# A change to a kernel

A Trainium2 kernel in Tile. Each change is traced through the code before it is run; then its result is given, and at the end why.

## The inputs

From the reference program:

~~~python
kernel_name = 'mk_conv_attn_hybrid_d4_conv_nhwc128_369ff0'
~~~

The reference program's inputs, by name, type and shape:

~~~text
x: float32 [4, 64, 64, 128]
L0_conv_w_in: float32 [128, 512]
L0_conv_conv_w: float32 [3, 3, 1, 256]
L0_conv_conv_b: float32 [256]
L0_conv_w_xproj: float32 [256, 40]
L0_conv_w_dt: float32 [8, 256]
L0_conv_b_dt: float32 [256]
L0_conv_A_log: float32 [256, 16]
L0_conv_D_param: float32 [256]
L0_conv_ln_w: float32 [256]
L0_conv_ln_b: float32 [256]
L0_conv_w_out: float32 [256, 128]
L1_conv_Wf: float32 [128, 128]
L1_conv_bf: float32 [128]
L1_conv_Wi: float32 [128, 128]
L1_conv_bi: float32 [128]
L1_conv_Wd: float32 [128, 128]
L1_conv_bd: float32 [128]
L1_conv_A_real: float32 [64, 7, 7]
L1_conv_A_imag: float32 [64, 7, 7]
L1_conv_B_real: float32 [64, 7, 7]
L1_conv_B_imag: float32 [64, 7, 7]
L2_attn_rotation_params: float32 [16384]
L2_attn_entangle_params: float32 [16384]
L2_attn_Wq: float32 [128, 128]
L2_attn_Wk: float32 [128, 128]
L2_attn_Wv: float32 [128, 128]
L2_ffn_gate_w: float32 [64, 128]
L2_ffn_gate_b: float32 [64]
L2_ffn_weight1: float32 [64, 129, 512]
L2_ffn_weight2: float32 [64, 513, 128]
L3_attn_w_down: float32 [16, 128]
L3_attn_b_down: float32 [16]
L3_attn_in_proj_w: float32 [48, 16]
L3_attn_in_proj_b: float32 [48]
L3_attn_out_proj_w: float32 [16, 16]
L3_attn_out_proj_b: float32 [16]
L3_attn_w_up: float32 [128, 16]
L3_attn_b_up: float32 [128]
L3_attn_gate: float32 [1]
L3_attn_ln_gamma: float32 [128]
L3_attn_ln_beta: float32 [128]
L3_ffn_router_w: float32 [128, 8]
L3_ffn_router_b: float32 [8]
L3_ffn_expert_w: float32 [8, 128, 128]
L3_ffn_expert_b: float32 [8, 128]
~~~

## The kernel

This version passes the check below. Parts that the changes do not touch are left out, as marked.

~~~python
from contextlib import ExitStack
import concourse.bass as bass
from concourse import mybir
from concourse.masks import make_identity
F32 = mybir.dt.float32
U32 = mybir.dt.uint32
AF = mybir.ActivationFunctionType
ALU = mybir.AluOpType
AX = mybir.AxisListType
PSUM = bass.MemoryType.PSUM
DRAM = bass.MemoryType.DRAM
P = 128
B = 4
HW = 64
S = HW * HW
NT = S // P
D = 128
BLK = 512
NBLK = S // BLK
DI = 256
NST = 16
RANK = 8
TC = 64
NCHUNK = S // TC
NH0 = NST // 2
QC = 4
CG = 32
PADW = HW + 2
C = 64
KS = 7
STEPS = 16
UT = 8
E2 = 64
H2 = 512
EG = 4
DK = 16
NH = 4
HD = 4
WIN = 144
STRIDE = 72
HALF = 72
NW = (S - WIN) // STRIDE + 1
COVER = (NW - 1) * STRIDE + WIN
GW = 3
E3 = 8
def tl(pool, shape, tag, dtype=F32, bufs=None):
    return pool.tile(shape, dtype, name=tag, tag=tag, bufs=bufs)
class Common:
    def __init__(self, ctx, tc, cst):
        self.tc, self.nc = tc, tc.nc
        nc = tc.nc
        pool = ctx.enter_context(tc.tile_pool(name="common", bufs=1))
        self.pool = pool
        self.ident = tl(pool, [P, P], "ident")
        make_identity(nc, self.ident)
        self.gmat = tl(pool, [P, P], "gmat")
        nc.sync.dma_start(self.gmat, cst["gmat"])
        self.ones = tl(pool, [P, P], "ones")
        nc.vector.memset(self.ones, 1.0)
        self.eps5 = tl(pool, [P, 1], "eps5")
        nc.vector.memset(self.eps5, 1e-5)
        self.tiny = tl(pool, [P, 1], "tiny")
        nc.vector.memset(self.tiny, 1e-8)
    def rsqrt(self, out, var, tmp):
        nc = self.nc
        nc.scalar.activation(tmp, var, AF.Sqrt, bias=self.eps5[:, 0:1])
        nc.vector.reciprocal(out, tmp)
    def load_transposed(self, dst, src, pool, pp, tag, cols=P):
        nc = self.nc
        rows = src.shape[0]
        w = tl(pool, [P, P], "lt_in")
        nc.sync.dma_start(w[0:rows, 0:cols], src)
        ps = tl(pp, [P, BLK], tag)
        nc.tensor.transpose(ps[0:cols, 0:rows], w[0:rows, 0:cols], self.ident[0:rows, 0:rows])
        nc.vector.tensor_copy(dst, ps[0:cols, 0:rows])
    def transpose4(self, dst, src, pp, tag, act):
        nc = self.nc
        ps = tl(pp, [P, BLK], tag)
        for i in range(4):
            nc.tensor.transpose(ps[:, i * P : (i + 1) * P], src[:, i, :], self.ident)
        if act:
            nc.scalar.copy(dst, ps)
        else:
            nc.vector.tensor_copy(dst, ps)
    def group_norm(self, xT, stats, pool, pp, tag):
# ... lines 86 to 117 left out
            )
def softplus(nc, out, x, u, w):
    nc.scalar.activation(u, u, AF.Exp, scale=-1.0)
    nc.vector.tensor_scalar(w, u, 1.0, None, ALU.add)
    nc.vector.scalar_tensor_tensor(u, w, 1.0, u, ALU.subtract, ALU.subtract)
    nc.scalar.activation(w, w, AF.Ln)
    nc.vector.scalar_tensor_tensor(out, x, 0.0, u, ALU.max, ALU.subtract)
    nc.vector.tensor_tensor(out, out, w, ALU.add)
def layer0(cm, x, W, x1, also, kept):
    tc, nc = cm.tc, cm.nc
    wl = kept.enter_context(tc.tile_pool(name="l0k", bufs=1))
    dr = kept.enter_context(tc.tile_pool(name="l0dram", bufs=2, space=DRAM))
    with ExitStack() as ctx:
        ctx.enter_context(nc.allow_non_contiguous_dma(reason="parameters laid over partitions"))
        wp = ctx.enter_context(tc.tile_pool(name="l0w", bufs=1))
        big = ctx.enter_context(tc.tile_pool(name="l0big", bufs=3))
        tmp = ctx.enter_context(tc.tile_pool(name="l0t", bufs=10))
        t4 = ctx.enter_context(tc.tile_pool(name="l0t4", bufs=4))
        yb = ctx.enter_context(tc.tile_pool(name="l0y", bufs=2))
        p2 = ctx.enter_context(tc.tile_pool(name="l0p2", bufs=2))
        db = ctx.enter_context(tc.tile_pool(name="l0db", bufs=3, space=PSUM))
        pp = ctx.enter_context(tc.tile_pool(name="l0pp", bufs=1, space=PSUM))
        w_in = tl(wp, [P, 4 * P], "w_in")
        nc.sync.dma_start(w_in, W["w_in"])
        w_xp = tl(wp, [P, 2, RANK + 2 * NST], "w_xp")
        nc.sync.dma_start(w_xp, W["w_xproj"].rearrange("(h p) o -> p h o", p=P))
        w_dt = tl(wp, [RANK, DI], "w_dt")
        nc.sync.dma_start(w_dt, W["w_dt"])
        w_out = tl(wl, [P, 2, D], "w_out")
        nc.sync.dma_start(w_out, W["w_out"].rearrange("(h p) o -> p h o", p=P))
        vec = tl(wl, [P, 5, 2], "vec")
        for i, name in enumerate(("conv_b", "b_dt", "D_param", "ln_w", "ln_b")):
            nc.sync.dma_start(vec[:, i, :], W[name].rearrange("(h p) -> p h", p=P))
        A = tl(wp, [P, 2, 2, NH0], "A")
        for p in range(2):
            nc.sync.dma_start(
                A[p * TC : (p + 1) * TC].rearrange("p h g n -> p (h g) n"),
                W["A_log"][:, p * NH0 : (p + 1) * NH0].rearrange("(g d) n -> d g n", d=TC),
            )
        nc.scalar.activation(A, A, AF.Exp)
        nc.vector.tensor_scalar(A, A, -1.0, None, ALU.mult)
        d4 = tl(wp, [P, 2], "d4")
        nc.vector.tensor_scalar(d4, vec[:, 2, :], 4.0, None, ALU.mult)
        avg = tl(wl, [P, P], "avg")
        nc.vector.memset(avg, 1.0 / DI)
        mask = tl(wp, [P, TC], "mask")
        nc.vector.tensor_copy(mask[0:TC, :], cm.ident[0:TC, 0:TC])
        nc.vector.tensor_copy(mask[TC:P, :], cm.ident[TC:P, TC:P][:, ::-1])
        flip = tl(wp, [P, P], "flip")
        nc.vector.memset(flip, 0.0)
        for p in range(2):
            half = slice(p * TC, (p + 1) * TC)
            nc.vector.tensor_copy(flip[half, half], cm.ident[half, half][:, ::-1])
        both = tl(wp, [P, TC], "both")
        nc.vector.tensor_copy(both[0:TC, :], cm.ident[0:TC, 0:TC])
        nc.vector.tensor_copy(both[TC:P, :], cm.ident[TC:P, TC:P])
        cdiag = tl(wp, [3 * CG, 8, 3, CG], "cdiag")
        three = tl(wp, [3 * CG, CG], "three")
        cw = tl(wp, [3 * CG, 3, 8], "cw")
        for dy in range(3):
            rows = slice(dy * CG, (dy + 1) * CG)
            nc.vector.tensor_copy(three[rows], cm.ident[rows, rows])
            for dx in range(3):
                nc.sync.dma_start(
                    cw[rows, dx, :], W["conv_w"][dy, dx, 0].rearrange("(g p) -> p g", p=CG)
                )
        for g in range(8):
            for dx in range(3):
                nc.scalar.activation(
                    cdiag[:, g, dx, :], three, AF.Copy, scale=cw[:, dx, g : g + 1]
                )
        dA = []
        for i in range(2):
            t = tl(wp, [P, QC, 2, NH0, TC], f"dA{i}")
            for c in range(QC):
                nc.vector.memset(t[:, c, :, :, 0:1], 0.0)
            dA.append(t)
        yp = tl(pp, [P, 2, 2, TC], "yp")
        BT = tl(wp, [P, NCHUNK, NST], "BT")
        xc_d = tl(dr, [8, CG, PADW * PADW + 2], "xc_d", bufs=1)
        padded = []
        for i in range(2):
            t = tl(wp, [P, 8, PADW], f"padded{i}")
            nc.vector.memset(t, 0.0)
            padded.append(t)
        for h in range(2):
            frame = xc_d[4 * h : 4 * h + 4].rearrange("g p s -> (g p) s")
            line = padded[h].rearrange("p r w -> p (r w)")
            nc.sync.dma_start(frame[:, 0:PADW], line[:, 0:PADW])
            nc.sync.dma_start(frame[:, (PADW - 1) * PADW :], line[:, 0 : PADW + 2])
        dg_d = tl(dr, [NCHUNK, P, NST * TC], "dg_d", bufs=1)
        img = {}
        def begin(b):
            img[b] = {
                "zs": tl(dr, [P, 2, S], "zs"),
                "dl": tl(dr, [2, P, S], "dl_d"),
                "ct": tl(dr, [NCHUNK, NST, TC], "ct_d"),
                "xT": tl(dr, [2, S, P], "xT_d"),
                "dT": tl(dr, [2, NCHUNK, 2, TC, P], "dT_d"),
                "y0": tl(dr, [P, 2, S], "y0_d"),
                "yr": tl(dr, [P, 2, S], "yr_d"),
            }
        def tokens(b, k, pool=tmp):
            xb = tl(pool, [P, 4, D], "t2k")
            nc.sync.dma_start(
                xb, x[b, k * BLK : (k + 1) * BLK, :].rearrange("(t p) c -> p t c", p=P)
            )
            return xb
        def turned(ps, src):
            for i in range(4):
                nc.tensor.transpose(ps[:, i * P : (i + 1) * P], src[:, i, :], cm.ident)
        def front(b, bank):
            begin(b)
            stats = tl(p2, [P, NBLK, 6], "gn_st", bufs=1)
            xb = tokens(b, 0)
            for k in range(NBLK):
                ps = bank()
                turned(ps, xb)
                nc.vector.bn_stats(stats[:, k, :], ps)
                xb = tokens(b, (k + 1) % NBLK)
                yield
            mv = tl(p2, [P, 2], "gn_mv", bufs=1)
            nc.vector.bn_aggr(mv, stats)
            yield
            pm = bank()
            nc.tensor.matmul(pm[:, 0:1], lhsT=cm.gmat, rhs=mv[:, 0:1], start=True, stop=True)
            gm = tl(p2, [P, 4], "gn_s", bufs=1)
            nc.vector.tensor_copy(gm[:, 0:1], pm[:, 0:1])
            dv = tl(p2, [P, 2], "gn_d", bufs=1)
            nc.vector.tensor_tensor(dv[:, 0:1], mv[:, 0:1], gm[:, 0:1], ALU.subtract)
            nc.vector.scalar_tensor_tensor(
                dv[:, 1:2], dv[:, 0:1], dv[:, 0:1], mv[:, 1:2], ALU.mult, ALU.add
            )
            yield
            pv = bank()
            nc.tensor.matmul(pv[:, 0:1], lhsT=cm.gmat, rhs=dv[:, 1:2], start=True, stop=True)
# ... lines 254 to 259 left out
            for k in range(NBLK):
                cols = slice(k * BLK, (k + 1) * BLK)
                ps = bank()
                turned(ps, xb)
# ... lines 264 to 270 left out
                for i in (2, 3, 0, 1):
# ... lines 272 to 275 left out
                    if i > 1:
                        t = tl(tmp, [P, BLK], "t2k")
                        nc.scalar.activation(t, ps, AF.Silu)
                        nc.sync.dma_start(img[b]["zs"][:, i - 2, cols], t)
                    else:
                        nc.scalar.copy(
                            padded[i][:, :, 1 : HW + 1], ps.rearrange("p (r w) -> p r w", w=HW)
# ... lines 283 to 289 left out
        def shifted(i, pool, tag):
            k, h = divmod(i, 2)
            x3 = [tl(pool, [3 * CG, 2, 8 * PADW], tag) for _ in range(2)]
            for dy in range(3):
                s0 = (8 * k + dy) * PADW
                for i in range(2):
                    nc.sync.dma_start(
                        x3[i][dy * CG : (dy + 1) * CG],
                        xc_d[4 * h + 2 * i : 4 * h + 2 * i + 2, :, s0 : s0 + 8 * PADW]
                        .rearrange("g p s -> p g s"),
                    )
            return x3
        def middle(b, bank, pool, tag, ahead):
            ready = [shifted(i, pool, tag) for i in range(ahead)]
            for k in range(NBLK):
                cols = slice(k * BLK, (k + 1) * BLK)
                xa = []
                for h in range(2):
# ... lines 308 to 328 left out
                    for i in range(4):
                        nc.tensor.transpose(
                            ps[:, i * P : (i + 1) * P], xa[h][:, i * P : (i + 1) * P], cm.ident
                        )
                    t = tl(tmp, [P, 4, P], "t2k")
# ... lines 334 to 338 left out
                ps = bank()
                n = RANK + 2 * NST
                for h in range(2):
                    nc.tensor.matmul(
# ... lines 343 to 350 left out
                nc.sync.dma_start(
                    img[b]["ct"][8 * k : 8 * k + 8].rearrange("c n t -> n c t"),
                    xd[RANK + NST : n, :].rearrange("n (c t) -> n c t", t=TC),
                )
                yield
                ps = bank()
                pb = ps[:, 0 : 8 * NST].rearrange("p (c n) -> p c n", n=NST)
                for c in range(8):
                    for j in range(2):
                        nc.tensor.matmul(
                            pb[j * TC : (j + 1) * TC, c, :],
                            lhsT=xr[0:n, c, :] if j else xd[0:n, c * TC : (c + 1) * TC],
                            rhs=cm.ident[0:n, RANK : RANK + NST], start=True, stop=True,
                        )
                nc.vector.tensor_copy(BT[:, 8 * k : 8 * k + 8, :], pb)
# ... lines 366 to 391 left out
                for h in range(2):
                    t = None
                    for j in range(2):
                        ps = bank()
                        if j == 0:
                            for i in range(4):
                                nc.tensor.transpose(
                                    ps[:, i * P : (i + 1) * P], rs[h][:, i * P : (i + 1) * P],
                                    cm.ident,
                                )
                        else:
                            nc.tensor.matmul(
                                ps, lhsT=flip, rhs=t.rearrange("p t c -> p (t c)"),
# ... lines 405 to 414 left out
        def back(b, bank, tmp=tmp, t4=t4):
            def fetched(k, *names):
                ts = [tl(t4, [P, 2, BLK], "t4k") for _ in names]
                for t, name in zip(ts, names):
                    nc.sync.dma_start(t, img[b][name][:, :, k * BLK : (k + 1) * BLK])
                return ts
            (y0,) = fetched(0, "y0")
            yield
            for k in range(NBLK):
                cols = slice(k * BLK, (k + 1) * BLK)
                xr = tokens(b, k, tmp)
                y, zl = fetched(k, "yr", "zs")
# ... lines 427 to 475 left out
        def place(I):
            u, c = divmod(I, NCHUNK)
            return divmod(u, 2) + (c,)
        def views(t, c):
            return (
                t[:, c * TC : (c + 1) * TC],
                t[:, c::TC],
                t[:, S - (c + 1) * TC : S - c * TC],
                t[:, TC - 1 - c :: TC],
            )
        def load(q):
            b, h, c = place(q * QC)
            cols = slice(c * TC, (c + QC) * TC)
            dp = tl(p2, [P, 2, QC, TC], "dp")
            for p in range(2):
                nc.sync.dma_start(
                    dp[p * TC : (p + 1) * TC].rearrange("p g c t -> p g (c t)"),
                    img[b]["dl"][h, :, cols].rearrange("(g d) t -> d g t", d=TC),
                )
            return {"dp": dp, "dA": dA[q % 2], "h": h}
        def begun(w):
            h, dp = w["h"], w["dp"]
            a0 = tl(p2, [P, QC, 2, NH0], "a0")
            for g in range(2):
                nc.gpsimd.tensor_tensor(
                    a0[:, :, g, :], A[:, h, g, :].unsqueeze(1).to_broadcast([P, QC, NH0]),
                    dp[:, g, :, 0:1].to_broadcast([P, QC, NH0]), ALU.mult,
                )
            w["a0"] = a0
        def decay(w, part):
            for gn in range(4 * part, 4 * part + 4):
                g, n = divmod(gn, NH0)
                nc.scalar.activation(
                    w["dA"][:, :, g, n, 1:], w["dp"][:, g, :, 1:],
                    AF.Exp, scale=A[:, w["h"], g, n : n + 1],
                )
        def fetch(I):
            b, h, c = place(I)
            ct = tl(p2, [P, NH0, TC], "ct", bufs=4)
            for p in range(2):
                nc.sync.dma_start(
                    ct[p * TC : (p + 1) * TC].rearrange("p n t -> p (n t)"),
                    img[b]["ct"][c, p * NH0 : (p + 1) * NH0, :].rearrange("n t -> (n t)")
                    .unsqueeze(0).to_broadcast([TC, NH0 * TC]),
                )
            xo = tl(p2, [P, 2, P], "xo", bufs=3)
            dt = tl(p2, [P, P], "dt", bufs=3)
            nc.sync.dma_start(dt, img[b]["dT"][h, c].rearrange("j r c -> (j r) c"))
            xT = img[b]["xT"][h]
            rows = (
                slice(c * TC, (c + 1) * TC), slice(c, S, TC),
                slice(S - (c + 1) * TC, S - c * TC), slice(TC - 1 - c, S, TC),
            )
            for j in range(2):
                for kp in range(2):
                    nc.sync.dma_start(
                        xo[j * TC : (j + 1) * TC, kp, :], xT[rows[2 * j + kp], :]
                    )
            dg = tl(p2, [P, NST, TC], "dg", bufs=3)
            if h:
                nc.sync.dma_start(dg, dg_d[c].rearrange("p (n t) -> p n t", t=TC))
            inp[I] = {"ct": ct, "xo": xo, "dg": dg, "dt": dt}
        def first(w):
            nc.scalar.activation(w["a0"], w["a0"], AF.Exp)
        def start(I):
            b, h, c = place(I)
            return {"c": c, "h": h, "w": quads[I // QC], **inp.pop(I)}
        def diagonal(q):
            if q["h"]:
                return
            for n in range(NST):
                nc.scalar.activation(
                    q["dg"][:, n, :], mask, AF.Copy, scale=BT[:, q["c"], n : n + 1]
                )
            nc.sync.dma_start(dg_d[q["c"]], q["dg"].rearrange("p n t -> p (n t)"))
        def inputs(q):
            q["du"] = tl(p2, [P, 2, P], "du")
            nc.vector.tensor_tensor(
                q["du"], q["xo"], q["dt"].unsqueeze(1).to_broadcast([P, 2, P]), ALU.mult
            )
        def products(q, kp):
            bs = [tl(db, [P, 2 * NH0, TC], "db") for _ in range(2)]
            for g in range(2):
                for j in range(2):
                    half = slice(j * TC, (j + 1) * TC)
                    for p in range(2):
                        nc.tensor.matmul(
                            bs[j][p * TC : (p + 1) * TC, g * NH0 : (g + 1) * NH0, :],
                            lhsT=q["du"][half, kp, g * TC : (g + 1) * TC],
                            rhs=q["dg"][half, p * NH0 : (p + 1) * NH0, :],
                            start=True, stop=True,
                        )
            return bs
        def scan(I, q, kp, bs, st, old, new):
            c = q["c"]
            us = slice(2 * kp, 2 * kp + 2)
            for j in range(2):
                u = 2 * kp + j
                if c:
                    nc.vector.tensor_tensor(
                        bs[j][:, :, 0], bs[j][:, :, 0], old[:, u, :], ALU.add
                    )
                nc.vector.tensor_tensor_scan(
                    st[:, u].rearrange("p n t -> p (n t)"),
                    q["w"]["dA"][:, c % QC].rearrange("p g n t -> p (g n t)"),
                    bs[j].rearrange("p n t -> p (n t)"),
                    0.0, ALU.mult, ALU.add,
                )
            if c + 1 < NCHUNK:
                nc.gpsimd.tensor_tensor(
                    new[:, us, :], st[:, us, :, TC - 1],
                    quads[(I + 1) // QC]["a0"][:, (c + 1) % QC]
                    .rearrange("p g n -> p (g n)").unsqueeze(1)
                    .to_broadcast([P, 2, 2 * NH0]),
                    ALU.mult,
                )
            sv = st[:, us].rearrange("p j (g n) t -> p (j g) (n t)", g=2)
            nc.gpsimd.tensor_tensor(
                sv, sv,
                q["ct"].rearrange("p n t -> p (n t)").unsqueeze(1)
                .to_broadcast([P, 4, NH0 * TC]),
                ALU.mult,
            )
        def total(I, part):
            b, h, c = place(I)
            st = states[I]
            if part == 0:
                if c % 8 == 0:
                    for i in range(2):
                        ys[i] = tl(yb, [P, 8 * TC], f"yr{i}")
                if c % (NCHUNK // 2) == 0:
                    ys[2] = tl(yb, [P, HW, TC], "yc")
            for n in range(4 * part, 4 * part + 4):
                for p in range(2):
                    nc.tensor.matmul(
                        yp[p * TC : (p + 1) * TC], lhsT=both,
                        rhs=st[:, :, p * NH0 + n, :], start=(n == 0), stop=(n == NH0 - 1),
                    )
            if part == 0:
                return
            r = c % 8
# ... lines 617 to 620 left out
            for j in range(2):
                for kp in range(2):
                    yj = yp[:, kp, j, :]
                    nc.scalar.copy(vs[2 * j + kp], yj[:, ::-1] if j else yj)
            del states[I]
            if r == 7:
                for i, r0 in enumerate((c - 7, NCHUNK - 1 - c)):
                    to = img[b]["yr"][:, h, r0 * TC : (r0 + 8) * TC]
                    if c < NCHUNK // 2:
                        nc.sync.dma_start(to, ys[i])
                    else:
                        nc.gpsimd.dma_start(to, ys[i], accum_op=ALU.add)
            if c % (NCHUNK // 2) == NCHUNK // 2 - 1:
                for r in range(2):
                    rows = slice(r * S // 2, (r + 1) * S // 2)
                    nc.gpsimd.dma_start(
                        img[b]["y0"][:, h, rows],
                        ys[2].rearrange("p r w -> p (r w)")[:, rows], accum_op=ALU.add,
                    )
        def turn_bank():
            return tl(db, [P, BLK], "db")
        def own_bank():
            return tl(pp, [P, BLK], "bg")
        def run(*gens):
            for g in gens:
                yield from g
        for _ in run(front(0, turn_bank), middle(0, turn_bank, t4, "t4k", 2)):
            pass
        N = 2 * B * NCHUNK
        states, quads, inp, ys = {}, {0: load(0), 1: load(1)}, {}, [None] * 3
        carry = None
        begun(quads[0])
        first(quads[0])
        for part in range(4):
            decay(quads[0], part)
        fetch(0)
        fetch(1)
        nxt = start(0)
        diagonal(nxt)
        inputs(nxt)
        beside, clock = None, [0]
        def wait(I):
            while clock[0] < I:
                yield
        engines = {mybir.EngineType.PE, mybir.EngineType.Activation, mybir.EngineType.DVE}
        with tc.manual_schedule(engines=engines):
            for I in range(N):
                b, h, c = place(I)
                clock[0] = I
                if h == 0 and c == 5:
                    gens = [back(b - 1, own_bank) if b else also(
                        padded[0][:, 0:4, 1 : HW + 1], tmp, t4, own_bank
                    )]
                    if b + 1 < B:
                        gens += [
                            front(b + 1, own_bank), wait(I - c + NCHUNK),
                            middle(b + 1, own_bank, t4, "t4k", 2),
                        ]
                    beside = run(*gens)
                if h and c == NCHUNK - QC - 1:
                    for _ in beside:
                        pass
                now, nxt = nxt, None
                if c % QC == QC - 1 and I + QC + 1 < N:
                    quads[I // QC + 2] = load(I // QC + 2)
                if c % QC == 0:
                    quads.pop(I // QC - 1, None)
                w = quads.get(I // QC + 1)
                if I + 2 < N:
                    fetch(I + 2)
                st = tl(big, [P, 4, 2 * NH0, TC], "big")
                states[I] = st
                new = tl(p2, [P, 4, 2 * NH0], "cy")
                if I + 1 < N:
                    nxt = start(I + 1)
                    diagonal(nxt)
                bs = products(now, 0)
                scan(I, now, 0, bs, st, carry, new)
                if I > 1:
                    total(I - 2, 0)
                if beside:
                    next(beside, None)
                if w:
                    if c % QC == 1:
# ... lines 705 to 707 left out
                    decay(w, c % QC)
                bs = products(now, 1)
                if nxt:
                    inputs(nxt)
                scan(I, now, 1, bs, st, carry, new)
                if beside:
                    next(beside, None)
                if I > 1:
                    total(I - 2, 1)
                if beside and h == 0 and c % 4 == 2:
                    next(beside, None)
                carry = new
            for I in range(N - 2, N):
                for part in range(2):
                    total(I, part)
        return lambda bank, tmp, t4: back(B - 1, bank, tmp, t4)
def spectra(cm, W, cst, sp_d, kern, tmp, t4, bank):
# ... lines 725 to 739 left out
    def table(k):
        dft = tl(tmp, [P, BLK], "t2k")
        nc.sync.dma_start(dft, cst["dft"][:, k * BLK : (k + 1) * BLK])
        return dft
    dft = table(0)
    tiny = cm.tiny[:, 0:1]
    for k in range(NBLK):
# ... lines 747 to 776 left out
        nc.vector.tensor_tensor(w[:, 0], w[:, 3], w[:, 0], ALU.mult)
        u, half = divmod(k, 2)
        tok = slice(4 * half, 4 * half + 4)
        nc.sync.dma_start(sp_d[:, u, 0:4, tok].rearrange("p a t c -> p a (t c)"), pl)
        nc.sync.dma_start(sp_d[:, u, 4, tok].rearrange("p t c -> p (t c)"), w[:, 0])
        yield
def recurrence_and_attention(cm, x1, W, V, G, sp_d, x2, xh_d, lg_d, last):
    tc, nc = cm.tc, cm.nc
    with ExitStack() as ctx:
        ctx.enter_context(nc.allow_non_contiguous_dma(reason="parameters laid over partitions"))
        wp = ctx.enter_context(tc.tile_pool(name="rw", bufs=1))
        wcat = tl(wp, [P, 3, P], "wcat")
        bcat = tl(wp, [P, 3, P], "bcat")
        for i, name in enumerate(("f", "i", "d")):
            nc.sync.dma_start(wcat[:, i, :], W["W" + name])
            nc.sync.dma_start(bcat[:, i, :], W["b" + name].unsqueeze(0).to_broadcast([P, P]))
        nc.vector.tensor_scalar(bcat[:, 0, :], bcat[:, 0, :], 2.0, None, ALU.add)
        wq = tl(wp, [P, P], "wq")
        wk = tl(wp, [P, P], "wk")
# ... lines 796 to 804 left out
        with tc.tile_pool(name="rwp", bufs=2) as lp, tc.tile_pool(
            name="rwps", bufs=2, space=PSUM
        ) as pp:
            foldT = tl(lp, [P, P], "foldT", bufs=1)
            neg = tl(lp, [1, P], "neg", bufs=1)
            nc.vector.memset(neg, -1.0)
            nc.vector.tensor_copy(foldT, cm.ident)
            nc.sync.dma_start(foldT[P - 1 : P, 0 : P - 1], neg[:, 0 : P - 1])
            nc.vector.memset(foldT[:, P - 1 : P], 0.0)
            def product(dst, lhsT, rhs):
                ps = tl(pp, [P, BLK], "mm")
                nc.tensor.matmul(ps[:, 0:P], lhsT=lhsT, rhs=rhs, start=True, stop=True)
                nc.vector.tensor_copy(dst, ps[:, 0:P])
# ... lines 818 to 820 left out
            ):
                a, b, c = [tl(lp, [P, P], f"lw{i}") for i in range(3)]
                cm.load_transposed(a, V[pre].rearrange("(d e) -> d e", e=D), lp, pp, "mm")
                cm.load_transposed(b, V[name], lp, pp, "mm")
                product(c, a, b)
                product(dst, foldT, c)
# ... lines 827 to 830 left out
            b = tl(lp, [P, P], "lw1")
            cm.load_transposed(b, V["Wv"], lp, pp, "mm")
            product(wv[:, 0:D], foldT, b)
            nc.vector.tensor_copy(wv[:, D : D + 1], cm.ident[:, P - 1 : P])
            cm.load_transposed(gwT, G["gate_w"], lp, pp, "mm")
        bp = ctx.enter_context(tc.tile_pool(name="rb", bufs=2))
        up = ctx.enter_context(tc.tile_pool(name="ru", bufs=1))
        p2 = ctx.enter_context(tc.tile_pool(name="r2", bufs=2))
        ep = ctx.enter_context(tc.tile_pool(name="re", bufs=3))
        qk = ctx.enter_context(tc.tile_pool(name="rqk", bufs=4, space=PSUM))
        avp = ctx.enter_context(tc.tile_pool(name="rav", bufs=2, space=PSUM))
        bg = ctx.enter_context(tc.tile_pool(name="rbg", bufs=1, space=PSUM))
        dr = ctx.enter_context(tc.tile_pool(name="rdram", bufs=2, space=DRAM))
        img = {}
        def free_bank():
            return tl(qk, [P, BLK], "qk")
        def own_bank():
            return tl(bg, [P, BLK], "bg")
        def block_bank():
            return tl(bg, [P, BLK], "blk")
        def rows(a, b, k):
            return a[b, k * BLK : (k + 1) * BLK, :].rearrange("(t p) c -> p t c", p=P)
        def turned(ps, src):
            for i in range(4):
                nc.tensor.transpose(ps[:, i * P : (i + 1) * P], src[:, i, :], cm.ident)
        def inverse_root(out, var):
            nc.vector.tensor_scalar(out, var, 1e-5, None, ALU.add)
            nc.gpsimd.tensor_tensor(
                out, out, qrow[:, P - 1 : P].to_broadcast([P, out.shape[1]]), ALU.pow
            )
        def query(b, k, bank):
            cols = slice(k * BLK, (k + 1) * BLK)
            ps = bank()
            xT = img[b]["xT"][:, cols]
# ... lines 865 to 876 left out
        def prepare(b, bank):
            me = img[b] = {
                "x": tl(bp, [P, NT, D], "x"), "xT": tl(bp, [P, S], "xT"),
                "nk": tl(bp, [P, NT], "nk"), "t": tl(dr, [1, S, D], "t"), "a": {},
            }
            stats = tl(up, [P, NBLK, 6], "gn_st")
# ... lines 883 to 915 left out
            for i in range(2):
                nc.vector.tensor_scalar(
                    both[:, i, :], cm.ident, gm[:, 2 + i : 3 + i], None, ALU.mult
                )
            yield
# ... lines 921 to 932 left out
        def unit(b, u, bank, gm, both):
            me = img[b]
            us = slice(u * UT, (u + 1) * UT)
            sh = [P, UT, 2, C]
            xt = tl(p2, [P, UT, D], "xt")
# ... lines 938 to 965 left out
            def fl(a):
                return a.rearrange("p t r c -> p (t r c)")
            def fh(a):
                return a.rearrange("p t c -> p (t c)")
            def rc(a):
                return a.rearrange("p t (r c) -> p t r c", c=C)
            fg, ig, h = [rc(z[:, i]) for i in range(3)]
            xn, t1, t2 = [tl(up, sh, n) for n in ("xn", "t1", "t2")]
            def tt(out, a, b, op):
                nc.vector.tensor_tensor(out, a, b, op)
                return out
# ... lines 977 to 983 left out
            yield
            nc.vector.tensor_scalar(fl(t2), fl(t1), 1.0, None, ALU.add)
            yield
            yield
# ... lines 988 to 1000 left out
            def both2(a):
                return a.unsqueeze(2).to_broadcast(sh)
# ... lines 1003 to 1017 left out
            yield
            def half(tag):
                return tl(up, [P, UT, C], tag)
            def stt(out, a, x, b, op0, op1):
                nc.vector.scalar_tensor_tensor(fh(out), fh(a), x, fh(b), op0, op1)
                return out
            def square(out, a):
                nc.scalar.activation(fh(out), fh(a), AF.Square)
                return out
            fr, fi = fg[:, :, 0, :], fg[:, :, 1, :]
            de = tt(half("de"), fr, fi, ALU.mult)
            tt(de, de, n2, ALU.mult)
            yield
            tr = tt(half("tr"), fr, fi, ALU.add)
            tt(tr, tr, ar, ALU.mult)
            yield
            trq = square(half("trq"), tr)
            deq = square(half("deq"), de)
            b1 = stt(half("b1"), tr, 1.0, de, ALU.add, ALU.mult)
            yield
            tt(t1, inp, both2(ar), ALU.mult)
# ... lines 1039 to 1042 left out
            yield
            tr2 = stt(half("tr2"), de, -2.0, trq, ALU.mult, ALU.add)
            tr2q = square(half("tr2q"), tr2)
            de4 = square(half("de4"), deq)
            yield
            p1 = stt(trq, tr, 1.0, trq, ALU.add, ALU.add)
# ... lines 1049 to 1055 left out
            tr4q = square(deq, tr4)
            pm = tt(half("pm"), tr, tr2, ALU.mult)
            yield
            qm = tt(tr2, tr2, de, ALU.add)
# ... lines 1060 to 1075 left out
            yield
            bs = tt(tr, tr, be, ALU.mult)
            tt(bs, bs, al, ALU.subtract)
            yield
            tt(bs, bs, p1, ALU.mult)
            stt(be, b1, 1.0, be, ALU.subtract, ALU.mult)
            yield
            tt(bs, bs, be, ALU.subtract)
            yield
            tt(t1, t1, fg, ALU.mult)
# ... lines 1086 to 1088 left out
            yield
            tt(t1, t1, both2(bs), ALU.mult)
            yield
            tt(inp, inp, xt.rearrange("p t (r c) -> p t r c", c=C), ALU.add)
# ... lines 1093 to 1121 left out
            for i in range(2):
                k = 2 * u + i
                cols = slice(k * BLK, (k + 1) * BLK)
                ps = bank()
                turned(ps, x[:, 4 * k : 4 * k + 4, :])
# ... lines 1127 to 1131 left out
                for j in range(4):
                    tok = slice(j * P, (j + 1) * P)
                    nc.tensor.matmul(
                        ps[:, tok], lhsT=me["xT"][:, cols][:, tok], rhs=wk, start=True, stop=True
# ... lines 1136 to 1144 left out
                yield
            nc.vector.tensor_scalar(me["nk"][:, us], me["nk"][:, us], -1.0, None, ALU.mult)
            yield
        def finish(b, k):
# ... lines 1149 to 1172 left out
        def gate(b, k):
# ... lines 1174 to 1198 left out
            yield
            half = slice(b % 2 * E2, (b % 2 + 1) * E2)
            ps = block_bank()
            nc.tensor.matmul(ps[half, :], lhsT=gwT, rhs=xhT, start=True, stop=True)
            lg = tl(p3, [P, BLK], "lg")
            nc.scalar.activation(lg[half, :], ps[half, :], AF.Identity, bias=gb[half, :])
            nc.sync.dma_start(lg_d[half, b // 2, k * BLK : (k + 1) * BLK], lg[half, :])
            yield
        with ExitStack() as l0:
            tmp = l0.enter_context(tc.tile_pool(name="rl2k", bufs=5))
            t4 = l0.enter_context(tc.tile_pool(name="rl4k", bufs=4))
            turn = [0]
            def either_bank():
                turn[0] += 1
                return own_bank() if turn[0] % 2 else block_bank()
            rest = last(either_bank, tmp, t4)
            for i, _ in enumerate(prepare(0, free_bank)):
                if i % 2:
                    next(rest, None)
            for _ in rest:
                pass
        p3 = ctx.enter_context(tc.tile_pool(name="r3", bufs=2))
        NP = NT // 2
        seq = [(b, k, p) for b in range(B) for k in range(NBLK) for p in range(NP)]
        avs, res, es, done = {}, {}, {}, {}
        own, side = None, iter(())
        def scores(g):
            b, k, p = seq[g]
# ... lines 1227 to 1239 left out
        def steps(*gens):
            for s in gens:
                yield from s
        engines = {mybir.EngineType.PE, mybir.EngineType.Activation, mybir.EngineType.DVE}
        with tc.manual_schedule(engines=engines):
            scores(0)
# ... lines 1246 to 1248 left out
            for g, (b, k, p) in enumerate(seq):
                if k == 0 and p == 0:
                    own = prepare(b + 1, own_bank) if b + 1 < B else iter(())
                if p == 0:
                    for _ in side:
# ... lines 1254 to 1269 left out
                if g + 2 < len(seq):
                    scores(g + 2)
                next(own, None)
                if g + 2 < len(seq):
                    nc.scalar.activation(es[g + 2], es[g + 2], AF.Exp)
                next(own, None)
                e = es.pop(g)
                for j in range(2):
# ... lines 1278 to 1282 left out
                    if j == 0 or p % 2:
                        next(own, None)
                next(side, None)
            for _ in steps(finish(*seq[-1][0:2]), gate(*seq[-1][0:2])):
                pass
def experts(cm, W, xa, xh_d, lg_d, x2):
    tc, nc = cm.tc, cm.nc
    NC2 = H2 // P
    with ExitStack() as ctx:
        ctx.enter_context(nc.allow_non_contiguous_dma(reason="small rows"))
        wl = ctx.enter_context(tc.tile_pool(name="xwl", bufs=5))
        wp = ctx.enter_context(tc.tile_pool(name="xw", bufs=1))
        mm = ctx.enter_context(tc.tile_pool(name="xmm", bufs=6, space=PSUM))
        acc = ctx.enter_context(tc.tile_pool(name="xacc", bufs=2, space=PSUM))
        dr = ctx.enter_context(tc.tile_pool(name="xdram", bufs=1, space=DRAM))
# ... lines 1298 to 1319 left out
        AHEAD = 5
# ... lines 1321 to 1323 left out
        with tc.tile_pool(name="xb", bufs=1) as bp, tc.tile_pool(name="x2", bufs=2) as p2:
            for pr in range(2):
# ... lines 1326 to 1331 left out
                nc.vector.reciprocal(sm[:, 2:3], sm[:, 1:2])
                nc.vector.tensor_scalar(lg, lg, sm[:, 2:3], None, ALU.mult)
                top = tl(p2, [P, 8], "top")
                nc.vector.max(top, lg)
# ... lines 1336 to 1339 left out
                for k in range(NBLK):
# ... lines 1341 to 1349 left out
                    cm.transpose4(
                        wT.rearrange("p a c -> p (a c)"),
                        lg[:, k * BLK : (k + 1) * BLK].rearrange("p (a c) -> p a c", c=P),
                        mm, "mm", act=True,
                    )
                    for j in range(4):
                        for i in range(2):
                            half = slice(i * E2, (i + 1) * E2)
                            nc.tensor.matmul(
                                po[half, 0:D], lhsT=wT[:, j, half], rhs=xs[i][:, j, :],
                                start=(4 * k + j == 0), stop=(4 * k + j == NT - 1),
                            )
                pe = tl(p2, [P, D], "pe")
                nc.scalar.copy(pe, po[:, 0:D])
                ps = tl(mm, [P, BLK], "mm")
                nc.tensor.transpose(ps[:, 0:P], pe, cm.ident)
                nc.vector.tensor_copy(
                    pooled[:, :, 2 * pr : 2 * pr + 2],
                    ps[:, 0:P].rearrange("p (i e) -> p e i", e=E2),
                )
        oe_d = tl(dr, [B, E2, D], "oe_d")
        oute = tl(wp, [P, 2, D], "oute")
        with tc.tile_pool(name="xh", bufs=3) as hp:
            for e0 in range(0, E2, EG):
                w1, w2, b1 = ready.pop(0)
                ph = tl(mm, [P, H2], "mm")
                for j in range(EG):
                    nc.tensor.matmul(
# ... lines 1378 to 1384 left out
                hT = tl(hp, [P, NC2, P], "hT")
                cm.transpose4(hT.rearrange("p c h -> p (c h)"), hh, mm, "mm", act=False)
                po = tl(acc, [P, BLK], "acc")
                for c in range(NC2):
                    for j in range(EG):
                        col = slice(32 * j, 32 * j + 32)
                        nc.tensor.matmul(
                            po[col, 0:D], lhsT=hT[:, c, col], rhs=w2[:, j, c, :],
# ... lines 1393 to 1405 left out
        with tc.tile_pool(name="xt", bufs=6) as tp:
            for b in range(B):
                half = slice((b % 2) * E2, (b % 2 + 1) * E2)
                for k in range(NBLK):
                    t = tl(tp, [P, 4, D], "t")
                    nc.sync.dma_start(
                        t, xa[b, k * BLK : (k + 1) * BLK, :].rearrange("(t p) c -> p t c", p=P)
                    )
                    ps = tl(mm, [P, 4, D], "mm")
                    for i in range(4):
                        tok = slice((4 * k + i) * P, (4 * k + i + 1) * P)
                        nc.tensor.matmul(
                            ps[:, i, :], lhsT=wt[half, b // 2, tok], rhs=oute[half, b // 2, :],
                            start=True, stop=True,
                        )
# ... lines 1421 to 1424 left out
def layer3(cm, W, M, cst, x2, out):
    tc, nc = cm.tc, cm.nc
    R = DK + 1
    G = 4
    NM = (NW + G - 1) // G
    QC = 96
    QN = 2 * WIN // QC
    with ExitStack() as ctx:
        ctx.enter_context(nc.allow_non_contiguous_dma(reason="parameters laid over partitions"))
        wp = ctx.enter_context(tc.tile_pool(name="cw", bufs=1))
        bp = ctx.enter_context(tc.tile_pool(name="cb", bufs=1))
        p2 = ctx.enter_context(tc.tile_pool(name="c2", bufs=2))
        tp = ctx.enter_context(tc.tile_pool(name="ct", bufs=2))
        qp = ctx.enter_context(tc.tile_pool(name="cq", bufs=2))
        ep = ctx.enter_context(tc.tile_pool(name="ce", bufs=10))
        sp = ctx.enter_context(tc.tile_pool(name="cs", bufs=2, space=PSUM))
        pp = ctx.enter_context(tc.tile_pool(name="cp", bufs=2, space=PSUM))
        op = ctx.enter_context(tc.tile_pool(name="co", bufs=1, space=PSUM))
        xp = ctx.enter_context(tc.tile_pool(name="cx", bufs=1, space=PSUM))
        dr = ctx.enter_context(tc.tile_pool(name="cdram", bufs=2, space=DRAM))
        wdT = tl(wp, [P, DK], "wdT")
        cm.load_transposed(wdT, W["w_down"], p2, pp, "mm")
        bdn = tl(wp, [P, DK], "bdn")
        nc.sync.dma_start(bdn, W["b_down"].unsqueeze(0).to_broadcast([P, DK]))
# ... lines 1449 to 1455 left out
        wuT = tl(wp, [DK, D], "wuT")
        cm.load_transposed(wuT, W["w_up"], p2, pp, "mm", cols=DK)
        wo = tl(wp, [DK, R], "wo")
        nc.sync.dma_start(wo[:, 0:DK], W["out_proj_w"])
# ... lines 1460 to 1466 left out
        SQ = S // 4
        at = tl(wp, [P, SQ], "at")
# ... lines 1469 to 1523 left out
        def own_bank():
            return tl(xp, [P, BLK], "x")
        def shared_bank():
            return tl(pp, [P, BLK], "mm")
        def free_bank():
            return tl(sp, [P, 2, BLK], "s")[:, 0, :]
        def rows(a, b, k):
            return a[b, k * BLK : (k + 1) * BLK, :].rearrange("(t p) c -> p t c", p=P)
        def block(a, b, k, tag="tin"):
            t = tl(tp, [P, 4, D], tag)
            nc.sync.dma_start(t, rows(a, b, k))
            return t
# ... lines 1536 to 1551 left out
        def normalise(dst, src, rs):
            for i in range(4):
                nc.scalar.activation(
                    dst[:, i, :], src[:, i, :], AF.Identity,
                    bias=rs[:, 1, i : i + 1], scale=rs[:, 0, i : i + 1],
                )
        def turned4(ps, src):
            for i in range(4):
                nc.tensor.transpose(ps[:, i * P : (i + 1) * P], src[:, i, :], cm.ident)
# ... lines 1561 to 1615 left out
                def three():
                    return bank()[:, 0 : GW * WIN].rearrange("p (m q) -> p m q", q=WIN)
# ... lines 1618 to 1819 left out
        NB = NBLK // 2
        NTH = NT // 2
        def chosen(b, bank):
            me = img[b]
            for half in range(2):
                yield from some(me["t"], b, NB * half, bank)
# ... lines 1826 to 1933 left out
        AHEAD = 4
        LAST = B * NM
        light, heavy = [], []
        def step(todo):
            while todo:
                try:
                    next(todo[0])
                    return
                except StopIteration:
                    todo.pop(0)
        def passed(b, bank):
            yield from back(b, bank)
            if b + 1 < B:
                heavy.append(chosen(b, own_bank))
        def last():
            for half in range(2):
                while img[B - 1].get("done", 0) < NB * (half + 1):
                    yield
                yield from some(img[B - 1]["t"], B - 1, NB * half, free_bank)
# ... lines 1953 to 1995 left out
def hybrid_kernel(tc, I, cst, out):
    def part(prefix):
        return {k[len(prefix) :]: v for k, v in I.items() if k.startswith(prefix)}
    nc = tc.nc
    x = I["x"].rearrange("b r w c -> b (r w) c")
    out = out.rearrange("b r w c -> b (r w) c")
    with ExitStack() as ctx:
        cm = Common(ctx, tc, cst)
        dram = ctx.enter_context(tc.tile_pool(name="x1", bufs=1, space=DRAM))
        x1 = tl(dram, [B, S, D], "x1")
        sp_d = tl(dram, [P, NT // UT, 5, UT, C], "sp_d")
        def also(*a):
            return spectra(cm, part("L1_conv_"), cst, sp_d, *a)
# ... lines 2009 to 2020 left out
_INS = (
# ... lines 2022 to 2034 left out
_OUT = (B, HW, HW, D)
def _constants():
    import numpy as np
    gmat = np.kron(np.eye(P // 4), np.full((4, 4), 0.25)).astype(np.float32)
    iota = np.tile(np.arange(E3, dtype=np.float32), (P, 1))
# ... lines 2040 to 2049 left out
def kernel(**inputs):
# ... lines 2051 to 2055 left out
    arrays, I, cst = {}, {}, {}
    for group, names in ((I, {n: inputs[n] for n in _INS}), (cst, _constants())):
        for name, a in names.items():
            a = np.ascontiguousarray(a)
            arrays[f"in_{name}"] = a
            group[name] = nc.dram_tensor(
                f"in_{name}", a.shape, mybir.dt.from_np(a.dtype), kind="ExternalInput"
            ).ap()
    out = nc.dram_tensor("out_0", _OUT, F32, kind="ExternalOutput").ap()
# ... lines 2065 to 2069 left out
~~~

## The check

Each version is built for the chip and then run in the instruction-level simulator with its race detector on. The run must end, and the outputs must be finite and agree with the reference within bounds. A version can fail by a data race, a semaphore race, a deadlock, NaN or inf, wrong values, a read of memory that it has not written, or a refusal by the build. The simulator fills memory that was never written with NaN and refuses most reads of bytes that still belong to an earlier tile. Tile gives a tile its slot at its first write; tiles of one tag take their slots in the order in which the code first writes them, while other ready work may be reordered; a deadlock over slots is found when the kernel is built.

## Change 1, to the kernel above

~~~diff
--- before.py
+++ after.py
@@ -24,6 +24,7 @@
 NCHUNK = S // TC
 NH0 = NST // 2
 QC = 4
+QR = 32
 CG = 32
 PADW = HW + 2
 C = 64
@@ -160,9 +161,11 @@
         nc.vector.tensor_scalar(d4, vec[:, 2, :], 4.0, None, ALU.mult)
         avg = tl(wl, [P, P], "avg")
         nc.vector.memset(avg, 1.0 / DI)
-        mask = tl(wp, [P, TC], "mask")
-        nc.vector.tensor_copy(mask[0:TC, :], cm.ident[0:TC, 0:TC])
-        nc.vector.tensor_copy(mask[TC:P, :], cm.ident[TC:P, TC:P][:, ::-1])
+        mask = tl(wp, [P, QR], "mask")
+        for r in range(4):
+            rows = slice(r * QR, (r + 1) * QR)
+            part = cm.ident[rows, rows]
+            nc.vector.tensor_copy(mask[rows, :], part[:, ::-1] if r > 1 else part)
         flip = tl(wp, [P, P], "flip")
         nc.vector.memset(flip, 0.0)
         for p in range(2):
@@ -205,7 +208,7 @@
             line = padded[h].rearrange("p r w -> p (r w)")
             nc.sync.dma_start(frame[:, 0:PADW], line[:, 0:PADW])
             nc.sync.dma_start(frame[:, (PADW - 1) * PADW :], line[:, 0 : PADW + 2])
-        dg_d = tl(dr, [NCHUNK, P, NST * TC], "dg_d", bufs=1)
+        dg_d = tl(dr, [NCHUNK, P, NST * QR], "dg_d", bufs=1)
         img = {}
         def begin(b):
             img[b] = {
@@ -531,9 +534,9 @@
                     nc.sync.dma_start(
                         xo[j * TC : (j + 1) * TC, kp, :], xT[rows[2 * j + kp], :]
                     )
-            dg = tl(p2, [P, NST, TC], "dg", bufs=3)
+            dg = tl(p2, [P, NST, QR], "dg", bufs=3)
             if h:
-                nc.sync.dma_start(dg, dg_d[c].rearrange("p (n t) -> p n t", t=TC))
+                nc.sync.dma_start(dg, dg_d[c].rearrange("p (n t) -> p n t", t=QR))
             inp[I] = {"ct": ct, "xo": xo, "dg": dg, "dt": dt}
         def first(w):
             nc.scalar.activation(w["a0"], w["a0"], AF.Exp)
@@ -555,16 +558,21 @@
             )
         def products(q, kp):
             bs = [tl(db, [P, 2 * NH0, TC], "db") for _ in range(2)]
-            for g in range(2):
-                for j in range(2):
-                    half = slice(j * TC, (j + 1) * TC)
-                    for p in range(2):
-                        nc.tensor.matmul(
-                            bs[j][p * TC : (p + 1) * TC, g * NH0 : (g + 1) * NH0, :],
-                            lhsT=q["du"][half, kp, g * TC : (g + 1) * TC],
-                            rhs=q["dg"][half, p * NH0 : (p + 1) * NH0, :],
-                            start=True, stop=True,
-                        )
+            for j, r, g in (
+                (0, 0, 0), (0, 1, 1), (1, 0, 0), (1, 1, 1),
+                (0, 1, 0), (0, 0, 1), (1, 1, 0), (1, 0, 1),
+            ):
+                rows = slice((2 * j + r) * QR, (2 * j + r + 1) * QR)
+                t0 = (1 - r if j else r) * QR
+                for p in range(2):
+                    nc.tensor.matmul(
+                        bs[j][
+                            p * TC : (p + 1) * TC, g * NH0 : (g + 1) * NH0, t0 : t0 + QR
+                        ],
+                        lhsT=q["du"][rows, kp, g * TC : (g + 1) * TC],
+                        rhs=q["dg"][rows, p * NH0 : (p + 1) * NH0, :],
+                        start=True, stop=True,
+                    )
             return bs
         def scan(I, q, kp, bs, st, old, new):
             c = q["c"]
~~~

### Trace

1. Hunks in order.
 - `QR = 32` is a new module constant.
 - `mask` shrinks from [128, 64] to [128, 32], filled by four 32-partition copies from `cm.ident[rows, rows]`, reversed for `r > 1`.
 - `dg_d` becomes [64, 128, 16*32] in DRAM.
 - `dg`, tag "dg" with three slots, becomes [128, 16, 32], and its reload uses `t=QR`.
 - `products` now issues sixteen matmuls, each with K = 32 and 8×32 output columns, into the two `bs` tiles of tag "db". It issued eight before, with K = 64 and 512 columns.

2. Names. `part` and `rows` are assigned in the body of `layer0`. The nested `decay(w, part)` and `total(I, part)` take their own parameter, and `fetch` and `products` assign their own `rows`. The later `for part in range(4)` rebinds `part` before use. `QR` is global. Nothing printed still reads a 64-wide `mask` or `dg`: `diagonal` writes `q["dg"][:, n, :]` from `mask`, so both sides are [128, 32]. Part of `middle` is left out and cannot be checked for these names. No shape disagreement shows in the printed lines.

3. Who writes `mask`? The rows for r = 0..3 are 0:32, 32:64, 64:96 and 96:128, and each copy covers all 32 columns. All 4096 elements are therefore written before the first `diagonal`. The copies start on partitions 0, 32, 64 and 96, with source and destination on the same quadrant, so the operands are plain.

4. Is the arithmetic the same? Before, j = 0 put token k at column k, and j = 1 put row k of its half at column 63 - k.
 - j=0, r=1, local row 5: the old column is 37. The new mask column is 5 and `t0` = 32, which gives 37.
 - j=1, r=0, local row 5: the old column is 58. The new mask column is 31 - 5 = 26 and `t0 = (1 - 0) * 32` = 32, which gives 58.
 - j=1, r=1, local row 31: the old column is 0. The mask column is 0 and `t0` = 0, which gives 0.
 
 The dropped products were multiplications by zero. Values agree.

5. Coverage of `bs`. For each j, the tuple list holds (r, g) = (0,0), (1,1), (1,0), (0,1), so all four pairs occur, each with p = 0 and 1. With `t0` in {0, 32}, every [p, g, t] block is written exactly once. The scan's read of `bs[j].rearrange("p n t -> p (n t)")` finds no unwritten column.

6. The DRAM round trip. With h = 0, `diagonal` writes `dg_d[c]` as 512 values per partition. With h = 1, `fetch` reads the same 512 with `t=QR`. Later images rewrite the same region on the next h = 0 pass, as before; the edges follow the same tile accesses. The size is consistent on both sides.

7. Banks and legality. One `bs` tile is 16*64*4 = 4096 bytes, two banks. Group g occupies 8*64*4 = 2048 bytes, exactly one bank, so no matmul crosses a bank. Three "db" slots take six banks, `yp` one and "bg" one, for a total of eight, unchanged. Operand starts 0/32/64/96 and output starts 0/64 are start positions that the Trainium skill's TensorE page permits. The output steps 64 floats between rows of 32, which that skill describes only as slow.

8. Accumulate flags. Every matmul has `start=True`. A second one in the same bank and quadrants clears the bits but not the data, then overwrites its own columns. Nothing accumulates, so the earlier 32 columns survive.

9. Row tiles per bank. In the old code `half` selected the row tile and `bs[j]` the bank pair, so row tile 0 wrote only `bs[0]` and row tile 64 only `bs[1]`. Within one call, no bank saw two row tiles.

 In the new code, by row tile start and bank:
 - (0,0,0): 0 to bs0/g0
 - (0,1,1): 32 to bs0/g1
 - (1,0,0): 64 to bs1/g0
 - (1,1,1): 96 to bs1/g1
 - (0,1,0): 32 to bs0/g0
 - (0,0,1): 0 to bs0/g1
 - (1,1,0): 96 to bs1/g0
 - (1,0,1): 64 to bs1/g1

 Each of the four banks is written by two different row tiles, on the same 64 partitions for each p.

10. Does anything order the two writers? For bs0/g0, p = 0, they are the first and ninth matmuls. Both are on PE, and Tile puts only queue order between two TensorE instructions. The Trainium skill's PSUM page says that different row tiles may not access one bank at the same time, that the ISA does not prevent it and that software must synchronise; overlap raises the collision error. Queue order is start order, and matmuls on distinct row groups run concurrently about 4 ns apart. No semaphore or DVE read stands between the first and ninth matmuls.

11. Can the interleave close it? The ninth shares row tile 32 and column half 0 with the third, (0,1,1), p = 0, so it must stream after that one. The third started after the first with an equal column count, and the skill's TensorE page reports matmuls ending in program order. In time, the first's writes should then have drained before the ninth's begin. That argument is indirect: it orders the pair through a third matmul on another bank and leaves a margin of a few nanoseconds. A detector that requires an explicit order between row tiles sharing a bank would not count it. The pattern repeats in every call: both kp halves, all 512 trips.

12. Slots and deadlock. `bs[0]` is still written first and `bs[1]` second, and both scans release them as before. `turn_bank` is used only before the loop. The wait pattern is unchanged.

13. Weighing. Values, shapes, coverage, space and slot order close. The remaining fault is two row tiles writing one PSUM bank with only queue order between them, met at the first `products` call. The interleave makes physical overlap unlikely, so a pass is quite possible. The forecast leans narrowly to a reported bank conflict.

Verdict before the run: it fails with a data race (chance of passing: 46 in 100).

### Result

The version failed with a data race.

~~~text
PsumBankConflict: PSUM bank conflict (core 0): PE WRITE(db_1820) and the earlier PE WRITE(db_1820) both use PSUM bank 2, partitions 0-31, and nothing orders them: the earlier instruction is PE instruction #595 and engine PE is only synchronized with PE instructions through #594. PSUM collision: two Tensor Engine matmuls from different row tiles (stationary operands at SBUF partitions 0 and 32, tiling mode 32x64) write the same PSUM bank quadrant (partitions 0-63 and 0-63) without ordering. The PE array runs different row tiles of one tiling mode concurrently; on trn2 this is NRT error 1004 (PSUM_COLLISION) at 4 or more fp32 columns per matmul and silently wrong sums at 1-2 columns.
Prior Instruction I-1822 :  PE Matmult wait:S[DVE_49]>=99 out=[dt.float32@db_1820_set:[[1024, 64], [64, 8], [1, 32]]] in=[dt.float32@dg_1757_set:[[512, 32], [1, 256]], dt.float32@du_1786_set:[[256, 32], [1, 64]]] start_tensor_calc=True stop_tensor_calc=True tile_size=(32, 64) tile_position=(0, 0) 
Current Instruction I-1830 :  PE Matmult out=[dt.float32@db_1820_set+32:[[1024, 64], [64, 8], [1, 32]]] in=[dt.float32@dg_1757_set+16384:[[512, 32], [1, 256]], dt.float32@du_1786_set+8192:[[256, 32], [1, 64]]] start_tensor_calc=True stop_tensor_calc=True tile_size=(32, 64) tile_position=(32, 0) 
~~~

## Trying a fix

Steps 9 and 10 found it: PE #595 (I-1822, row tile 0) and I-1830 (row tile 32, columns +32) are the first and ninth matmuls into `db_1820`, bank 2. A repair must put a wait on another engine between each bank's row tiles.

~~~diff
--- before.py
+++ after.py
@@ -559,8 +559,11 @@
         def products(q, kp):
             bs = [tl(db, [P, 2 * NH0, TC], "db") for _ in range(2)]
-            for j, r, g in (
-                (0, 0, 0), (0, 1, 1), (1, 0, 0), (1, 1, 1),
-                (0, 1, 0), (0, 0, 1), (1, 1, 0), (1, 0, 1),
-            ):
+            for i, (j, r, g) in enumerate((
+                (0, 0, 0), (0, 0, 1), (1, 1, 0), (1, 1, 1),
+                (0, 1, 0), (0, 1, 1), (1, 0, 0), (1, 0, 1),
+            )):
+                if i == 4:
+                    for t in bs:
+                        nc.vector.tensor_scalar(t[:, :, 0], t[:, :, 0], 0.0, None, ALU.add)
                 rows = slice((2 * j + r) * QR, (2 * j + r + 1) * QR)
                 t0 = (1 - r if j else r) * QR
~~~

The first four tuples fill `t0` = 0 with one row tile per bank. VectorE then rewrites column 0 of both banks unchanged, so it waits for those matmuls, and the other row tiles wait for it through Tile's bank tracking. Slots and first writes keep their order, so no deadlock is expected. The risks are a dependency tracked by bytes alone, since the later columns are disjoint, and a hidden fault further on. Chance of passing: 83 in 100.

The patched version passed the check.

The run confirms that the VectorE rewrite orders the row tiles for the detector; the patched version was not run on a chip. The patch cures the fault by adding two VectorE instructions per `products` call, for which the later row tiles wait. "Column 0 of both banks" is inexact: each of the two tiles spans two banks, and `t[:, :, 0]` touches both of them, so all four banks are covered. No other printed place needs mending. "a repair must" is too strong: a bank for each row tile would also do. The "ninth" is the call's ninth matmul, the fifth "into `db_1820`".

## Why change 1 failed

By the Trainium skill's PSUM page, different row tiles may not access one bank at the same time, and software must order them. The old kernel was protected because `half` tied each row tile to its own `bs[j]`. On the chip, overlapping writes would give error 1004. Whether these two overlap was not run: the ninth matmul reuses the array tile of the third, which ends after the first, so harm stays open.

The trace in hindsight. Steps 9 and 10 decided it, and they hold. Step 11's forecast that such a detector "would not count it" is settled by the message: the ordering through the third matmul is not accepted. Step 13's "physical overlap unlikely" was a guess about timing, and the result leaves it open. Step 2 rested partly on left-out lines of `middle`; the patched version keeps the same names, shapes and `QR` split and passed, so steps 2 to 6 stand in the simulator.

To carry over. When a matmul is split along the contraction into smaller row groups, list for each PSUM bank quadrant which row tiles write it; two different ones of one tiling mode need either separate banks or quadrants or an explicit ordering, such as a PE drain or a wait that follows the completion of the first one's matmuls, since an interleaved issue order does not count.
